# A change to a kernel

A Trainium2 kernel in Tile for eight cores. Each change is traced through the code before it is run; then its result is given, and at the end why.

## The inputs

From the reference program:

~~~python
kernel_name = 'mk_seq_preln_d1_jaxref_r8_8da034'
_drawn_inputs = setup_float32
def setup_float32(seed: int=0):
    np.random.seed(seed)
    _w = jnp.asarray
    def _L0_attn_setup():
        import jax, jax.numpy as jnp
        import numpy as np
        import math
        NUM_HEADS = 8
        EMB = 128
        HEAD_DIM = 128
        B, T = (1, 512)
        def sinusoidal_pe(T, d, dtype=jnp.float32):
            pos = jnp.arange(T, dtype=dtype)[:, None]
            inv_freq = jnp.exp(-math.log(10000.0) * jnp.arange(0, d, 2, dtype=dtype) / d)
            ang = pos * inv_freq[None, :]
            pe = jnp.zeros((T, d), dtype=dtype)
            pe = pe.at[:, 0::2].set(jnp.sin(ang))
            pe = pe.at[:, 1::2].set(jnp.cos(ang))
            return pe
        key = jax.random.key(0)
        ks = jax.random.split(key, 6)
        s = lambda fan_in: 1.0 / math.sqrt(fan_in)
        x = jax.random.normal(ks[0], (B, T, EMB), dtype=jnp.float32)
        Wq = jax.random.normal(ks[1], (EMB, NUM_HEADS * HEAD_DIM), dtype=jnp.float32) * s(EMB)
        bq = jax.random.normal(ks[2], (NUM_HEADS * HEAD_DIM,), dtype=jnp.float32) * s(EMB)
        Wkv = jax.random.normal(ks[3], (EMB, 2 * HEAD_DIM), dtype=jnp.float32) * s(EMB)
        bkv = jax.random.normal(ks[4], (2 * HEAD_DIM,), dtype=jnp.float32) * s(EMB)
        Wo = jax.random.normal(ks[5], (NUM_HEADS * HEAD_DIM, EMB), dtype=jnp.float32) * s(NUM_HEADS * HEAD_DIM)
        return {'x': x, 'Wq': Wq, 'bq': bq, 'Wkv': Wkv, 'bkv': bkv, 'Wo': Wo}
    _L0_attn_in = _L0_attn_setup()
    def _L0_ffn_setup():
        import jax, jax.numpy as jnp
        import numpy as np
        NUM_EXPERTS_TOTAL = 9
        TOP_K = 2
        key = jax.random.key(0)
        k0, k1, k2, k3, k4 = jax.random.split(key, 5)
        B, S, H, I = (2, 256, 128, 352)
        E = NUM_EXPERTS_TOTAL
        x = jax.random.normal(k0, (B, S, H), dtype=jnp.float32)
        Wr = jax.random.normal(k1, (H, E), dtype=jnp.float32) * 0.02
        Wg = jax.random.normal(k2, (E, H, I), dtype=jnp.float32) * 0.02
        Wu = jax.random.normal(k3, (E, H, I), dtype=jnp.float32) * 0.02
        Wd = jax.random.normal(k4, (E, I, H), dtype=jnp.float32) * 0.02
        return {'x': x, 'Wr': Wr, 'Wg': Wg, 'Wu': Wu, 'Wd': Wd}
    _L0_ffn_in = _L0_ffn_setup()
    _d = {'L0_attn_x': _L0_attn_in['x'], 'L0_attn_Wq': _L0_attn_in['Wq'], 'L0_attn_bq': _L0_attn_in['bq'], 'L0_attn_Wkv': _L0_attn_in['Wkv'], 'L0_attn_bkv': _L0_attn_in['bkv'], 'L0_attn_Wo': _L0_attn_in['Wo'], 'L0_ffn_Wr': _L0_ffn_in['Wr'], 'L0_ffn_Wg': _L0_ffn_in['Wg'], 'L0_ffn_Wu': _L0_ffn_in['Wu'], 'L0_ffn_Wd': _L0_ffn_in['Wd']}
    _x0 = _d['L0_attn_x']
    _d['L0_attn_x'] = jax.random.normal(jax.random.fold_in(jax.random.key(0), 1), (8, 512, 128), dtype=_x0.dtype)
    del _x0
    return _d
def setup_float32(seed=0):
    import zlib
    import numpy as np
    out = dict(_drawn_inputs(seed))
    spreads = {}
    factors = {'L0_attn_bq': 2.984,
     'L0_ffn_Wr': 8.0,
     'L0_ffn_Wg': 8.0,
     'L0_ffn_Wu': 8.0,
     'L0_ffn_Wd': 8.0}
    for name, (base, spread) in spreads.items():
        noise = np.random.default_rng([zlib.crc32(name.encode()), seed]).standard_normal(out[name].shape)
        drawn = base * np.exp(spread * noise) if base else spread * noise
        out[name] = jnp.asarray(drawn.astype(out[name].dtype))
    for name, factor in factors.items():
        out[name] = (out[name] * factor).astype(out[name].dtype)
    return out
def setup_inputs():
    return {k: jnp.asarray(v).astype(jnp.bfloat16) for k, v in setup_float32(0).items()}
~~~

## The kernel

This version passes the check below.

~~~python
import math
from contextlib import ExitStack
import numpy as np
import concourse.bass as bass
from concourse import mybir
F32 = mybir.dt.float32
I32 = mybir.dt.int32
BF = mybir.dt.bfloat16
FH = mybir.dt.float16
ACT = mybir.ActivationFunctionType
ALU = mybir.AluOpType
AX = mybir.AxisListType
T, E, H, NE, I = 512, 128, 8, 9, 352
NT = T // 128
SCALE = 1.0 / math.sqrt(128)
SHIFT = 6.0
ORDER = [0, 1, 2, 3]
LAG = 4
NG = 28
MC = NG // 4
FULL = [(e, k) for e in range(NE) for k in range(2)]
MIXED = [(None, c) for c in range(MC)]
GROUPS = [FULL[n:n + 3] for n in range(0, 15, 3)] + [MIXED[0:3], MIXED[3:6], MIXED[6:] + FULL[15:17], FULL[17:]]
NGRP = len(GROUPS)
SLOW = 2
HDELAY = 1.1
GORDER = [[0, 1, 2, 3, 4, 5, 6, 7, 8]] * 3 + [[0, 5, 1, 6, 2, 7, 3, 4, 8]]
OFFLOAD = ((0, 1), (1, 1), (2, 1), (3, 1), (0, 3), (1, 3), (2, 3), (3, 3))
NWARM = 10
PEB = (0,1,2)
R_HI = 64.0
R_LO = 2.0 ** -24
def input_shard_spec():
    return {"L0_attn_x": (("core_a", "core_b", "hbm"), None, None)}
def _pe_table():
    pos = np.arange(T, dtype=np.float64)[:, None]
    f = np.exp(-math.log(10000.0) * np.arange(0, E, 2, dtype=np.float64) / E)
    pe = np.zeros((T, E), np.float64)
    pe[:, 0::2] = np.sin(pos * f)
    pe[:, 1::2] = np.cos(pos * f)
    return np.ascontiguousarray(pe.T).astype(np.float16)
class Flow:
    def __init__(self):
        self.t = 0.0
        self.n = 0
        self.scale = 1.0
        self.due = []
    def at(self, delay, fn, cost=0.0):
        self.n += 1
        self.due.append((self.t + delay * self.scale, self.n, fn, cost))
        self.due.sort(key=lambda d: d[:2])
    def step(self):
        when, _, fn, cost = self.due.pop(0)
        fn()
        self.t += cost
    def main(self, cost, fn):
        while self.due and self.due[0][0] <= self.t:
            self.step()
        fn()
        self.t += cost
def kernel(tc, ins, outs):
    nc = tc.nc
    x, out = ins["L0_attn_x"], outs[0]
    Wq, bq, Wkv, bkv, Wo = (ins["L0_attn_" + n] for n in ("Wq", "bq", "Wkv", "bkv", "Wo"))
    Wr, Wg, Wu, Wd = (ins["L0_ffn_" + n] for n in ("Wr", "Wg", "Wu", "Wd"))
    ident_d = nc.inline_tensor(np.eye(128, dtype=np.float16), "ident")
    pe_d = nc.inline_tensor(_pe_table(), "pet")
    sel = np.zeros((128, NE, 128), np.float16)
    for e in range(NE):
        sel[e, e, :] = 1
    sel_d = nc.inline_tensor(sel, "sel")
    with ExitStack() as st:
        cp = st.enter_context(tc.sbuf_pool(name="const", bufs=1))
        sp = st.enter_context(tc.sbuf_pool(name="small", bufs=4))
        wp = st.enter_context(tc.sbuf_pool(name="work", bufs=4))
        nc.scalar.preload_act_table_set("exp_and_others")
        xt = cp.tile([128, NT, E], BF, name="xt")
        xr = x[0].rearrange("(t p) e -> p t e", p=128)
        nc.sync.dma_start(out=xt[:, 0:2], in_=xr[:, 0:2])
        nc.scalar.dma_start(out=xt[:, 2:4], in_=xr[:, 2:4])
        ident = cp.tile([128, 128], FH, name="identt")
        nc.sync.dma_start(out=ident[:], in_=ident_d[:, :])
        wkv = cp.tile([128, 256], BF, name="wkv")
        nc.scalar.dma_start(out=wkv[:], in_=Wkv[:, :])
        wq = cp.tile([128, 1024], BF, name="wq")
        nc.sync.dma_start(out=wq[:], in_=Wq[:, :])
        brow = cp.tile([10, 128], BF, name="brow")
        nc.scalar.dma_start(out=brow[0:8, :], in_=bq.rearrange("(h d) -> h d", d=128))
        nc.sync.dma_start(out=brow[8:10, :], in_=bkv.rearrange("(h d) -> h d", d=128))
        pet = cp.tile([128, T], FH, name="pett")
        nc.scalar.dma_start(out=pet[:], in_=pe_d[:, :])
        wo = cp.tile([128, H, E], BF, name="wo")
        nc.sync.dma_start(out=wo[:], in_=Wo.rearrange("(h d) e -> d h e", d=128))
        wr = cp.tile([128, NE], BF, name="wr")
        nc.sync.dma_start(out=wr[:], in_=Wr[:, :])
        wrh = cp.tile([128, NE], BF, name="wrh")
        selt = cp.tile([128, NE, 128], FH, name="selt")
        nc.sync.dma_start(out=selt[:], in_=sel_d[:, :, :])
        wg = cp.tile([128, NE, 256], BF, name="wg")
        wu = cp.tile([128, NE, 256], BF, name="wu")
        wd = cp.tile([128, NE, 2, E], BF, name="wd")
        wgm = cp.tile([128, NG, 32], BF, name="wgm")
        wum = cp.tile([128, NG, 32], BF, name="wum")
        wdm = cp.tile([128, MC, E], BF, name="wdm")
        for e0 in range(0, NE, 3):
            nc.sync.dma_start(out=wg[:, e0:e0 + 3, :], in_=Wg[e0:e0 + 3, :, 0:256].rearrange("e h i -> h e i"))
            nc.sync.dma_start(out=wu[:, e0:e0 + 3, :], in_=Wu[e0:e0 + 3, :, 0:256].rearrange("e h i -> h e i"))
        nc.sync.dma_start(out=wd[:, :, 0, :], in_=Wd[:, 0:128, :].rearrange("e i h -> i e h"))
        nc.sync.dma_start(out=wd[:, :, 1, :], in_=Wd[:, 128:256, :].rearrange("e i h -> i e h"))
        for m, W in ((wgm, Wg), (wum, Wu)):
            nc.sync.dma_start(out=m[:, 0:27, :].rearrange("p (e j) i -> p e (j i)", j=3), in_=W[:, :, 256:352].rearrange("e h i -> h e i"))
        pieces = []
        for r in range(4):
            lo = 96 * r
            while lo < 96 * (r + 1):
                hi = min(96 * (r + 1), (lo // 128 + 1) * 128)
                pieces.append((lo, hi, r, (NE - r + 3) // 4))
                lo = hi
        for lo, hi, r, ne in pieces:
            nc.sync.dma_start(out=wdm[lo % 128:lo % 128 + hi - lo, lo // 128::3, :][:, 0:ne, :],
                              in_=Wd[r::4, 256 + lo - 96 * r:256 + hi - 96 * r, :].rearrange("e i h -> i e h"))
        warm = cp.tile([128, 512], BF, name="warm")
        nc.vector.memset(warm[:], 0.0)
        ones = cp.tile([128, 1], F32, name="ones")
        nc.vector.memset(ones[:], 1.0)
        mhalf = cp.tile([128, 4], F32, name="mhalf")
        nc.gpsimd.memset(mhalf[:], -0.5)
        vwo = cp.tile([128, NT, H, 129], FH, name="vwo")
        nc.vector.memset(vwo[:, :, :, 128:129], 1.0)
        nc.vector.memset(wgm[:, 27, :], 0.0)
        nc.vector.memset(wum[:, 27, :], 0.0)
        nc.vector.memset(wdm[96:128, MC - 1, :], 0.0)
        cwT = cp.tile([128, T], FH, name="cwT")
        nc.vector.memset(cwT[:], 0.0)
        def rstd(var, n):
            ve = sp.tile([128, n], F32, name="bve%d" % n)
            nc.vector.tensor_scalar(ve[:], var, 1e-5, None, op0=ALU.add)
            rs = sp.tile([128, n], F32, name="brs%d" % n)
            nc.gpsimd.tensor_tensor(rs[:], ve[:], mhalf[:, 0:n], op=ALU.pow)
            return rs
        xn = cp.tile([128, NT, E], FH, name="xn")
        xnT = cp.tile([128, T], FH, name="xnT")
        kT = cp.tile([128, T], FH, name="kT")
        vT = cp.tile([128, T], FH, name="vT")
        qT = cp.tile([128, H, T], FH, name="qT")
        bT = cp.tile([128, 10], F32, name="bT")
        identb = cp.tile([128, 128], BF, name="identb")
        x1p = cp.tile([128, NT, E], F32, name="x1p")
        x2 = cp.tile([128, NT, E], FH, name="x2")
        x2T = cp.tile([128, T], FH, name="x2T")
        lrec = cp.tile([128, NT, H], F32, name="lrec")
        cw = cp.tile([128, NT, NE], FH, name="cw")
        of = cp.tile([128, NT, E], BF, name="of")
        every = cp.tile([128, NT, 8, E], BF, name="every")
        pp = st.enter_context(tc.psum_pool(name="ps", bufs=1))
        TAGS = {"mm": 3, "po0": 1, "po1": 1, "po2": 1, "ch": 2}
        def bank(tag, name, dt=F32):
            return pp.tile([128, 512 if dt == F32 else 1024], dt, name=name, tag=tag, bufs=TAGS[tag])
        fl = Flow()
        eng = mybir.EngineType
        first = ExitStack()
        first.enter_context(tc.manual_schedule(engines={eng.Activation, eng.DVE}))
        pwm = bank("mm", "pwm")
        for _ in range(NWARM):
            nc.tensor.matmul(pwm[:], warm[:, 0:128], warm[:], start=True, stop=True)
        def ln1_stats(g):
            mv = sp.tile([128, 2, 2], F32, name="bmv")
            sts = [sp.tile([128, 6], F32, name="bst") for _ in range(2)]
            for j in range(2):
                nc.vector.bn_stats(sts[j][:], xt[:, 2 * g + j, :])
            for j in range(2):
                nc.vector.bn_aggr(mv[:, j, :], sts[j][:])
            return mv, rstd(mv[:, :, 1], 2)
        def ln1_norm(g, mv, rs):
            for j in range(2):
                nc.vector.tensor_scalar(xn[:, 2 * g + j, :], xt[:, 2 * g + j, :], mv[:, j, 0:1], rs[:, j:j + 1],
                                        op0=ALU.subtract, op1=ALU.mult)
            pt = bank("ch", "pt", FH)
            for j in range(2):
                nc.tensor.transpose(pt[:, j * 128:(j + 1) * 128], xn[:, 2 * g + j, :], ident[:])
            if g == 0:
                nc.scalar.copy(xnT[:, 0:256], pt[:, 0:256])
                nc.vector.tensor_copy(identb[:], ident[:])
                pb = bank("po2", "pb", BF)
                nc.tensor.transpose(pb[:, 0:10], brow[:], identb[0:10, 0:10])
                return pb
            nc.vector.tensor_copy(xnT[:, 256:512], pt[:, 0:256])
        st0 = ln1_stats(0)
        st1 = ln1_stats(1)
        pb = ln1_norm(0, *st0)
        ln1_norm(1, *st1)
        nc.vector.tensor_copy(bT[:], pb[:, 0:10])
        def kproj(tag):
            pk = bank(tag, "pk")
            nc.tensor.matmul(pk[:], wkv[:, 0:128], xnT[:], start=True, stop=True)
            nc.vector.scalar_tensor_tensor(kT[:], pk[:], bT[:, 8:9], pet[:], op0=ALU.add, op1=ALU.add)
        def vproj(tag):
            pv = bank(tag, "pv")
            nc.tensor.matmul(pv[:], wkv[:, 128:256], xnT[:], start=True, stop=True)
            nc.vector.tensor_scalar(vT[:], pv[:], bT[:, 9:10], None, op0=ALU.add)
        def qproj(h, tag):
            pq = bank(tag, "pq")
            if h in (1, 4, 6):
                nc.tensor.matmul(pq[:], wq[:, h * 128:(h + 1) * 128], xnT[:], start=True, stop=True)
                nc.vector.scalar_tensor_tensor(qT[:, h, :], pq[:], bT[:, h:h + 1], pet[:], op0=ALU.add, op1=ALU.add)
            else:
                nc.tensor.matmul(pq[:], wq[:, h * 128:(h + 1) * 128], xnT[:], start=True, stop=False)
                nc.tensor.matmul(pq[:], ident[:], pet[:], start=False, stop=True)
                nc.scalar.activation(qT[:, h, :], pq[:], ACT.Identity, bias=bT[:, h:h + 1])
        def vwoproj(t, hh, tag, on_act):
            pw = bank(tag, "pw")
            nc.tensor.matmul(pw[:], vT[:, t * 128:(t + 1) * 128],
                             wo[:, hh * 4:hh * 4 + 4, :].rearrange("p h e -> p (h e)"), start=True, stop=True)
            (nc.scalar.copy if on_act else nc.vector.tensor_copy)(
                vwo[:, t, hh * 4:hh * 4 + 4, 0:128], pw[:].rearrange("p (h e) -> p h e", e=128))
        pTs, pos = {}, {}
        def score(i, hh, kt):
            ps = bank("mm", "ps")
            pT = wp.tile([128, 4, 128], FH, name="pT", bufs=9)
            pTs[i, hh, kt] = pT
            nc.tensor.matmul(ps[:], kT[:, kt * 128:(kt + 1) * 128],
                             qT[:, hh * 4:hh * 4 + 4, i * 128:(i + 1) * 128], start=True, stop=True)
            nc.scalar.activation(pT[:].rearrange("p h q -> p (h q)"), ps[:], ACT.Exp, bias=-SHIFT, scale=SCALE)
            if kt == i:
                nc.gpsimd.affine_select(pT[:], pT[:], pattern=[[0, 4], [1, 128]], compare_op=ALU.is_ge,
                                        fill=0.0, base=0, channel_multiplier=-1)
        def pv(i, hh, kt, first, last):
            if i not in pos:
                pos[i] = [bank("po%d" % b, "po%d" % b) for b in range(3)]
            po, pT = pos[i], pTs.pop((i, hh, kt))
            for h in range(hh * 4, hh * 4 + 4):
                c = (h % 3) * 129
                nc.tensor.matmul(po[h // 3][:, c:c + 129], pT[:, h - hh * 4, :], vwo[:, kt, h, :],
                                 start=(first and h % 3 == 0), stop=last, skip_group_check=True)
        osc = cp.tile([128, NT, H, E], FH, name="osc")
        def norm(i, parts, on_act=(), between=None):
            v = [pos[i][b][:, 0:387].rearrange("p (h c) -> p h c", c=129)[:, 0:min(3, H - 3 * b), :] for b in range(3)]
            for b in parts:
                nc.vector.reciprocal(lrec[:, i, b * 3:b * 3 + v[b].shape[1]], v[b][:, :, 128])
            if between:
                between()
            for b in parts:
                n = v[b].shape[1]
                if b in on_act:
                    for h in range(n):
                        nc.scalar.activation(osc[:, i, b * 3 + h, :], v[b][:, h, 0:128], ACT.Copy,
                                             scale=lrec[:, i, b * 3 + h:b * 3 + h + 1])
                else:
                    nc.vector.tensor_tensor(osc[:, i, b * 3:b * 3 + n, :], v[b][:, :, 0:128],
                                            lrec[:, i, b * 3:b * 3 + n].unsqueeze(2).to_broadcast([128, n, 128]), op=ALU.mult)
        chained, active, settled = set(), set(), set()
        cwd = nc.dram_tensor("cwd", [NT, NE, 128], FH)
        cwb = cp.tile([128, NT, NE, 128], FH, name="cwb")
        cwm = cp.tile([128, NT, MC, 128], FH, name="cwm")
        nc.gpsimd.memset(cwm[96:128, :, MC - 1, :], 0.0)
        def spread(i):
            nc.sync.dma_start(out=cwd[i], in_=cwT[0:NE, i * 128:(i + 1) * 128])
            if i not in PEB:
                nc.sync.dma_start(out=cwb[:, i], in_=cwd[i].unsqueeze(0).to_broadcast([128, NE, 128]))
            for lo, hi, r, ne in pieces:
                nc.sync.dma_start(out=cwm[lo % 128:lo % 128 + hi - lo, i, lo // 128::3, :][:, 0:ne, :],
                                  in_=cwd[i, r::4].unsqueeze(0).to_broadcast([hi - lo, ne, 128]))
        def chain(i, delay=1.5):
            q = slice(i * 128, (i + 1) * 128)
            S = {}
            def headsum():
                if len(active) == 2:
                    return fl.at(0.3, headsum, 0.6)
                active.add(i)
                ch = bank("ch", "ch")
                px = S["px"] = ch[:, 0:128]
                S["pt"] = ch[:, 128:192].bitcast(FH)
                S["pl"] = ch[:, 192:192 + NE]
                S["pc"] = ch[0:NE, 256:320].bitcast(FH)
                nc.tensor.matmul(px, identb[:], xt[:, i, :], start=True, stop=False)
                for h in range(H):
                    nc.tensor.matmul(px, ident[:], osc[:, i, h, :], start=False, stop=(h == H - 1))
                fl.at(0.7, stats)
                fl.at(0.8, lambda: nc.scalar.copy(x1p[:, i, :], px))
            def stats():
                stt = sp.tile([128, 6], F32, name="bst")
                nc.vector.bn_stats(stt[:], S["px"])
                S["stt"] = stt
                fl.at(0.25, aggr)
            def aggr():
                mv = S["mv"] = sp.tile([128, 2], F32, name="bmv2")
                nc.vector.bn_aggr(mv[:], S["stt"][:])
                fl.at(0.2, eps)
            def eps():
                S["rs"] = rstd(S["mv"][:, 1:2], 1)
                fl.at(0.75, normx)
            def normx():
                nc.vector.tensor_scalar(x2[:, i, :], S["px"], S["mv"][:, 0:1], S["rs"][:],
                                        op0=ALU.subtract, op1=ALU.mult)
                fl.at(0.45, tr, 0.07)
            def tr():
                nc.tensor.transpose(S["pt"], x2[:, i, :], ident[:])
                fl.at(0.2, trc)
            def trc():
                nc.vector.tensor_copy(x2T[:, q], S["pt"])
                settled.add(i)
                fl.at(0.35, logits, 0.02)
            def logits():
                settled.discard(i)
                nc.tensor.matmul(S["pl"], x2T[:, q], wrh[:], start=True, stop=True)
                fl.at(0.2, top2)
            def top2():
                pl = S["pl"]
                mx = S["mx"] = sp.tile([128, 8], F32, name="mx")
                nc.vector.max(mx[:], pl)
                th = S["th"] = sp.tile([128, 1], F32, name="th")
                fl.at(0.2, ranks)
            def ranks():
                pl, mx = S["pl"], S["mx"]
                nc.scalar.activation(S["th"][:], mx[:, 1:2], ACT.Tanh, scale=-1.0, bias=mx[:, 0:1])
                m2 = S["m2"] = sp.tile([128, NE], F32, name="m2")
                nc.vector.tensor_scalar(m2[:], pl, mx[:, 1:2], 0.5, op0=ALU.is_ge, op1=ALU.mult)
                fl.at(0.25, ranks2)
            def ranks2():
                pl, mx, m2 = S["pl"], S["mx"], S["m2"]
                m1 = S["m1"] = sp.tile([128, NE], F32, name="m1")
                nc.vector.scalar_tensor_tensor(m1[:], pl, mx[:, 0:1], m2[:], op0=ALU.is_ge, op1=ALU.subtract)
                fl.at(0.25, weights)
            def weights():
                nc.vector.scalar_tensor_tensor(cw[:, i, :], S["m1"][:], S["th"][:], S["m2"][:], op0=ALU.mult, op1=ALU.add)
                fl.at(0.35, cwt, 0.07)
            def cwt():
                nc.tensor.transpose(S["pc"], cw[:, i, :], ident[:])
                fl.at(0.2, cwc)
            def cwc():
                nc.vector.tensor_copy(cwT[0:NE, q], S["pc"])
                if i != 1:
                    spread(i)
                chained.add(i)
                settled.add(i)
                active.remove(i)
            fl.at(delay, headsum, 0.6)
        flag = cp.tile([1, 1], I32, name="flag")
        def check():
            a = sp.tile([128, NT * H], F32, name="inlo")
            b = sp.tile([128, NT * H], F32, name="inhi")
            cnt = sp.tile([128, 1], F32, name="cnt")
            r = lrec[:].rearrange("p t h -> p (t h)")
            nc.vector.tensor_scalar(a[:], r, R_LO, None, op0=ALU.is_ge)
            nc.vector.scalar_tensor_tensor(b[:], r, R_HI, a[:], op0=ALU.is_le, op1=ALU.mult, accum_out=cnt[:])
            def total():
                pf = bank("mm", "pf")
                nc.tensor.matmul(pf[0:1, 0:1], cnt[:], ones[:], start=True, stop=True)
                fl.at(0.2, lambda: nc.vector.tensor_scalar(flag[:], pf[0:1, 0:1], 128.0 * NT * H, None, op0=ALU.is_lt))
            fl.at(0.5, total, 0.1)
        units = []
        for i in ORDER:
            for hh in range(2):
                s = [(i, hh, kt) for kt in range(i, -1, -1)]
                units.append((s, s if i == 0 else [s[1], s[0]] + s[2:]))
        S = [u for s, _ in units for u in s]
        S.insert(3, S.pop(1))
        P = []
        for _, p in units:
            for n, u in enumerate(p):
                P.append((u, n == 0, n == len(p) - 1))
        def emit_pv():
            (i, hh, kt), first, last = P.pop(0)
            fl.main(0.27, lambda: pv(i, hh, kt, first, last))
            if last:
                if hh == 0:
                    fl.at(0.15, lambda: norm(i, (0,)))
                else:
                    if i < NT - 1:
                        fl.at(0.15, lambda: norm(i, (1, 2), (2,) if i in (1, 2) else ()))
                        if i < 2:
                            chain(i)
                    else:
                        fl.at(0.15, lambda: norm(i, (1, 2), between=check))
        def emit_s():
            if S:
                u = S.pop(0)
                fl.main(0.263, lambda: score(*u))
        xss, hds, pouts = {}, {}, {}
        gb = [0]
        def bcast(i, e0, again=False):
            if e0 == 0 and not again:
                xss[i] = wp.tile([128, NE, 128], FH, name="xs", bufs=2)
            pbc = bank("mm", "pbc")
            for e in range(e0, e0 + 3):
                nc.tensor.matmul(pbc[:, (e - e0) * 128:(e - e0 + 1) * 128], selt[:, e, :], cwT[:, i * 128:(i + 1) * 128],
                                 start=(e == e0), stop=True, skip_group_check=True)
            at = (lambda _, fn: fn()) if again else fl.at
            at(0.35, lambda: nc.vector.tensor_tensor(
                xss[i][:, e0:e0 + 3, :], pbc[:, 0:384].rearrange("p (e t) -> p e t", t=128),
                x2T[:, i * 128:(i + 1) * 128].unsqueeze(1).to_broadcast([128, 3, 128]), op=ALU.mult))
        def scale(i, again=False):
            if not again:
                xss[i] = wp.tile([128, NE, 128], FH, name="xs", bufs=2)
            nc.vector.tensor_tensor(xss[i][:], cwb[:, i], x2T[:, i * 128:(i + 1) * 128].unsqueeze(1).to_broadcast([128, NE, 128]),
                                    op=ALU.mult)
        kproj("mm")
        qproj(0, "po0")
        qproj(1, "mm")
        qproj(2, "po1")
        qproj(3, "po2")
        vproj("ch")
        emit_s()
        vwoproj(0, 0, "ch", False)
        qproj(4, "po0")
        qproj(5, "po1")
        emit_s()
        qproj(6, "po2")
        qproj(7, "ch")
        emit_s()
        vwoproj(0, 1, "ch", False)
        emit_s()
        vw = {0: (1, 0, False), 1: (1, 1, True), 3: (2, 0, True), 4: (2, 1, False), 8: (3, 0, True), 10: (3, 1, False)}
        npv = 0
        while P:
            if npv in vw:
                t, hh, on_act = vw[npv]
                fl.main(0.27, lambda: vwoproj(t, hh, "mm" if t > 1 else "ch", on_act))
            if npv == 7:
                nc.vector.tensor_scalar(wrh[:], wr[:], 0.5, None, op0=ALU.mult)
            npv += 1
            emit_s()
            emit_pv()
            if P and P[0][0] in ((3, 0, 0), (3, 1, 2), (3, 1, 3)):
                while 0 not in chained:
                    fl.step()
                fl.main(0.2, lambda: bcast(0, ((3, 0, 0), (3, 1, 2), (3, 1, 3)).index(P[0][0]) * 3))
        nc.scalar.preload_act_table_set("silu_and_others")
        fl.scale = 1.0
        wgc = wgm[:].rearrange("p (c s) i -> p c (s i)", c=MC)
        wuc = wum[:].rearrange("p (c s) i -> p c (s i)", c=MC)
        waiting = set()
        def gateup(i, g, again=False):
            pg = bank("po%d" % ((gb[0] - 1) % 2) if gb[0] and not again else "mm", "pg")
            gb[0] += not again
            pu = bank("mm", "pu")
            x2c = x2T[:, i * 128:(i + 1) * 128]
            n = len(GROUPS[g])
            mixed = sum(e is None for e, _ in GROUPS[g])
            for c, (e, k) in enumerate(GROUPS[g]):
                nc.tensor.matmul(pg[:, c * 128:(c + 1) * 128], wgc[:, k] if e is None else wg[:, e, k * 128:(k + 1) * 128], x2c,
                                 start=(c == 0), stop=True, skip_group_check=True)
            for c, (e, k) in enumerate(GROUPS[g]):
                nc.tensor.matmul(pu[:, c * 128:(c + 1) * 128], wuc[:, k] if e is None else wu[:, e, k * 128:(k + 1) * 128],
                                 x2c if e is None else xss[i][:, e, :], start=(c == 0), stop=True, skip_group_check=True)
            sg = wp.tile([128, 384], BF, name="sg", bufs=6)
            nc.scalar.activation(sg[:, 0:n * 128], pg[:, 0:n * 128], ACT.Silu)
            if not again:
                hds[i, g] = wp.tile([128, 384], BF, name="hd", bufs=11)
            hd = hds[i, g]
            def reweight():
                if mixed:
                    k = GROUPS[g][0][1]
                    nc.gpsimd.tensor_tensor(hd[:, 0:mixed * 128], hd[:, 0:mixed * 128],
                                            cwm[:, i, k:k + mixed].rearrange("p c t -> p (c t)"), op=ALU.mult)
            def product():
                nc.vector.tensor_mul(hd[:, 0:n * 128], sg[:, 0:n * 128], pu[:, 0:n * 128])
                reweight()
                waiting.discard((i, g))
            if again:
                product()
            elif (i, g) in OFFLOAD:
                uc = wp.tile([128, 384], BF, name="uc")
                nc.scalar.copy(uc[:, 0:n * 128], pu[:, 0:n * 128])
                nc.gpsimd.tensor_tensor(hd[:, 0:n * 128], sg[:, 0:n * 128], uc[:, 0:n * 128], op=ALU.mult)
                reweight()
            else:
                waiting.add((i, g))
                fl.at(HDELAY, product)
        emitted = {i: 0 for i in ORDER}
        def down(i, g):
            k = ORDER.index(i)
            if emitted[i] == 0:
                while k % 2 and len(active) == 2:
                    fl.step()
                pouts[i] = bank("ch" if k % 2 else "po2", "pout")
            while (i, g) in waiting:
                fl.step()
            hd = hds.pop((i, g))
            po = pouts[i][:, 0:128]
            first, last = emitted[i] == 0, emitted[i] == NGRP - 1
            emitted[i] += 1
            for c, (e, m) in enumerate(GROUPS[g]):
                nc.tensor.matmul(po, hd[:, c * 128:(c + 1) * 128], wdm[:, m, :] if e is None else wd[:, e, m, :],
                                 start=(first and c == 0), stop=(last and c == len(GROUPS[g]) - 1), skip_group_check=True)
            if last:
                fl.at(0.3, lambda: done(i, k, po))
        def done(i, k, po):
            nc.vector.tensor_add(of[:, i, :], po, x1p[:, i, :])
            cc.remote_dma_broadcast_einops(every[:, i], of[:, i, :], remote_sem=cc.sems[k], repeat="R (a b) f -> S (R a) b f", sizes={"a": 16})
        def exact():
            mask = cp.tile([128, 896], F32, name="mask")
            nc.gpsimd.memset(mask[:], 0.0)
            nc.gpsimd.affine_select(mask[:], mask[:], pattern=[[-1, 896]], compare_op=ALU.is_ge, fill=-1e30,
                                    base=384, channel_multiplier=1)
            ebase = cp.tile([128, 512], F32, name="ebase")
            nc.gpsimd.memset(ebase[:], math.e)
            with tc.For_i(0, NT) as i:
                with tc.For_i(0, H) as h:
                    ps = bank("mm", "fs")
                    nc.tensor.matmul(ps[:], qT[:, bass.ds(h, 1), bass.ds(i * 128, 128)].rearrange("p h q -> p (h q)"), kT[:],
                                     start=True, stop=True)
                    sm = wp.tile([128, 512], F32, name="fsm", bufs=1)
                    nc.vector.scalar_tensor_tensor(sm[:], ps[:], SCALE, mask[:, bass.ds(384 - i * 128, 512)], op0=ALU.mult, op1=ALU.add)
                    mx = sp.tile([128, 1], F32, name="fmx")
                    nc.vector.tensor_reduce(mx[:], sm[:], AX.X, ALU.max)
                    nc.vector.tensor_scalar(sm[:], sm[:], mx[:], None, op0=ALU.subtract)
                    pr = wp.tile([128, 512], F32, name="fpr", bufs=1)
                    nc.gpsimd.tensor_tensor(pr[:], ebase[:], sm[:], op=ALU.pow)
                    l = sp.tile([128, 1], F32, name="fl")
                    nc.vector.tensor_reduce(l[:], pr[:], AX.X, ALU.add)
                    r = sp.tile([128, 1], F32, name="fr")
                    nc.vector.reciprocal(r[:], l[:])
                    ph = wp.tile([128, 512], FH, name="fph", bufs=1)
                    nc.vector.tensor_copy(ph[:], pr[:])
                    pt = bank("ch", "fpt", FH)
                    for kt in range(NT):
                        nc.tensor.transpose(pt[:, kt * 128:(kt + 1) * 128], ph[:, kt * 128:(kt + 1) * 128], ident[:])
                    pts = wp.tile([128, 512], FH, name="fpts", bufs=1)
                    nc.vector.tensor_copy(pts[:], pt[:, 0:512])
                    po = bank("mm", "fo")
                    for kt in range(NT):
                        nc.tensor.matmul(po[:, 0:128], pts[:, kt * 128:(kt + 1) * 128],
                                         vwo[:, kt, bass.ds(h, 1), 0:128].rearrange("p h e -> p (h e)"),
                                         start=(kt == 0), stop=(kt == NT - 1))
                    nc.vector.tensor_scalar(osc[:, bass.ds(i, 1), bass.ds(h, 1), :].rearrange("p t h e -> p (t h e)"), po[:, 0:128], r[:], None, op0=ALU.mult)
                ch = bank("ch", "fch")
                px, pt, pl, pc = ch[:, 0:128], ch[:, 128:192].bitcast(FH), ch[:, 192:192 + NE], ch[0:NE, 256:320].bitcast(FH)
                nc.tensor.matmul(px, identb[:], xt[:, bass.ds(i, 1), :].rearrange("p t e -> p (t e)"), start=True, stop=False)
                for h in range(H):
                    nc.tensor.matmul(px, ident[:], osc[:, bass.ds(i, 1), h, :].rearrange("p t e -> p (t e)"), start=False, stop=(h == H - 1))
                nc.vector.tensor_copy(x1p[:, bass.ds(i, 1), :].rearrange("p t e -> p (t e)"), px)
                stt = sp.tile([128, 6], F32, name="bst")
                nc.vector.bn_stats(stt[:], px)
                mv = sp.tile([128, 2], F32, name="bmv2")
                nc.vector.bn_aggr(mv[:], stt[:])
                rs = rstd(mv[:, 1:2], 1)
                xf = wp.tile([128, E], FH, name="fx2", bufs=1)
                nc.vector.tensor_scalar(xf[:], px, mv[:, 0:1], rs[:], op0=ALU.subtract, op1=ALU.mult)
                nc.tensor.transpose(pt, xf[:], ident[:])
                xi = wp.tile([128, E], FH, name="fx2T", bufs=1)
                nc.vector.tensor_copy(xi[:], pt)
                nc.vector.tensor_copy(x2T[:, bass.ds(i * 128, 128)], xi[:])
                nc.tensor.matmul(pl, xi[:], wrh[:], start=True, stop=True)
                mx = sp.tile([128, 8], F32, name="mx")
                nc.vector.max(mx[:], pl)
                th = sp.tile([128, 1], F32, name="th")
                nc.scalar.activation(th[:], mx[:, 1:2], ACT.Tanh, scale=-1.0, bias=mx[:, 0:1])
                m2 = sp.tile([128, NE], F32, name="m2")
                nc.vector.tensor_scalar(m2[:], pl, mx[:, 1:2], 0.5, op0=ALU.is_ge, op1=ALU.mult)
                m1 = sp.tile([128, NE], F32, name="m1")
                nc.vector.scalar_tensor_tensor(m1[:], pl, mx[:, 0:1], m2[:], op0=ALU.is_ge, op1=ALU.subtract)
                cf = sp.tile([128, NE], FH, name="fcw")
                nc.vector.scalar_tensor_tensor(cf[:], m1[:], th[:], m2[:], op0=ALU.mult, op1=ALU.add)
                nc.tensor.transpose(pc, cf[:], ident[:])
                nc.vector.tensor_copy(cwT[0:NE, bass.ds(i * 128, 128)], pc)
            spread(0)
            for e0 in range(0, NE, 3):
                bcast(0, e0, True)
            for g in range(LAG):
                gateup(ORDER[0], GORDER[0][g], True)
        steps = [(i, g) for i in ORDER for g in GORDER[i]]
        for n in range(LAG):
            fl.main(0.4, lambda: gateup(*steps[n]))
        while fl.due:
            fl.step()
        unsafe = nc.values_load(flag[0:1, 0:1], min_val=0, max_val=1, engines=mybir.ALL_ENGINES)
        with tc.If(unsafe > 0, preferred_fallthrough_block=False):
            exact()
        first.close()
        st.enter_context(tc.manual_schedule(engines={eng.PE, eng.Activation, eng.DVE}))
        spread(1)
        chain(2, 0.1)
        chain(3, 2.5)
        with tc.collective(replica_groups=[list(range(8))], shared_outs=[every[:]], sems=NT) as cc:
            def slow(i, g):
                return (i, g) in OFFLOAD or GROUPS[g][0][0] is None
            todo = sorted(range(len(steps)), key=lambda n: n + LAG + (SLOW if slow(*steps[n]) else 0))
            for n in range(LAG, len(steps) + LAG + SLOW):
                if n < len(steps):
                    i, g = steps[n]
                    k = ORDER.index(i)
                    fl.main(0.066 * 2 * len(GROUPS[g]), lambda: gateup(i, g))
                    m = GORDER[i].index(g)
                    if k + 1 < NT and m in (5, 6, 7):
                        while ORDER[k + 1] not in chained:
                            fl.step()
                        if i + 1 in PEB:
                            fl.main(0.2, lambda: bcast(i + 1, (m - 5) * 3))
                        elif m == 6:
                            scale(i + 1)
                while todo and n >= todo[0] + LAG + (SLOW if slow(*steps[todo[0]]) else 0):
                    i, g = steps[todo.pop(0)]
                    fl.main(0.066 * len(GROUPS[g]), lambda: down(i, g))
            while fl.due:
                fl.step()
            for k, i in enumerate(ORDER):
                cc.wait_inc(cc.sems[k], 16, acquire=[every[:, i]])
                nc.sync.dma_start(out=out[:, i * 128:(i + 1) * 128, :].rearrange("r (a b) e -> r a (b e)", a=16), in_=every[:, i].rearrange("p b e -> p (b e)"))
~~~

## The check

Each version is built for the chip and then run in the instruction-level simulator with its race detector on. The run must end, and the outputs must be finite and agree with the reference within bounds. A version can fail by a data race, a semaphore race, a deadlock, NaN or inf, wrong values, a read of memory that it has not written, or a refusal by the build. The simulator fills memory that was never written with NaN and refuses most reads of bytes that still belong to an earlier tile. Tile gives a tile its slot at its first write; tiles of one tag take their slots in the order in which the code first writes them, while other ready work may be reordered; a deadlock over slots is found when the kernel is built.

## Change 1, to the kernel above

~~~diff
--- before.py
+++ after.py
@@ -426,7 +426,7 @@
                     fl.step()
                 fl.main(0.2, lambda: bcast(0, ((3, 0, 0), (3, 1, 2), (3, 1, 3)).index(P[0][0]) * 3))
         nc.scalar.preload_act_table_set("silu_and_others")
-        fl.scale = 1.0
+        fl.scale = 1.4
         wgc = wgm[:].rearrange("p (c s) i -> p c (s i)", c=MC)
         wuc = wum[:].rearrange("p (c s) i -> p c (s i)", c=MC)
         waiting = set()
~~~

### Trace

1. The diff has one hunk. `fl.scale = 1.0` becomes `fl.scale = 1.4` after the Silu preload. Every later `fl.at` delay is stretched 1.4 times, so the emission order of deferred callbacks moves. No shape, address, tag or semaphore is edited. Affected: `product` (1.1 becomes 1.54), `bcast` multiplies (0.35 becomes 0.49), stages of chains 2 and 3, `check`/`total`, `done` (0.42). Tags concerned: mm (3 banks), ch (2), po0–po2, and work tags hd (11), sg (6), xs (2).

2. Does a reader get emitted before its deferred writer? `down` has `while (i, g) in waiting: fl.step()`, so hd is written first. `while ORDER[k + 1] not in chained: fl.step()` guards cwT and x2T for `bcast`. For xs, experts 6–8 come from the third `bcast` at m=7. Their first reader is group 4 of the next block, with five gateups in between, against 0.49 of delay. Experts 0–5 are earlier still. This closes.

3. First phase, with the last pv at t=0. gateup 0 runs at 0.27 and gateup 1 at 0.67, after `norm(3, (1,2))` due 0.42 (queued before the change), so po1 is read before its reuse by gateup 2. `check` runs there, and `total` is due 1.37. gateup 2 runs at 1.07; `total` then precedes gateup 3 at 1.57. The mm tiles in order are pg0, pu0, pu1, pu2, pf, pu3. pg0 and pu1 are released by ScalarE; pu3 can wait for product 0 (due 1.81). VectorE's order is product 0, flag, product 2, none needing pu3. `while fl.due` empties the queue before `values_load(flag...)`, so flag is written.

4. Second phase: PE, ACT and DVE follow program order. Could a fourth mm tile wait for a DVE product queued behind a DVE instruction needing later PE work? That would be a cycle. Times restart at 0 with n=4.
- n=4: pu4, product due 1.54; chain 2's headsum is emitted at 0.396.
- n=5 at 1.194: product due 2.734. Product 4 is emitted, then pbc at 1.59.
- n=6 at 1.79: pu5, pbc, pu6 are live, three banks. At 2.186 the first multiply is emitted, then the second pbc.
- n=7 at 2.584: pu5, pu6 and pbc live, so pu7 is a fourth tile. The next DVE entries are the multiply (2.676) and product 5 (2.734). Both need only PE work already ahead of pu7, so a bank frees.
- n=8 at 3.378: product 6 comes first; three live.

5. Middle trips with chain stages. At n=9–12, gateup 1 and 3 of block 1 are in `OFFLOAD`, freeing pu through ACT, so mm holds at most two or three. Trc and top2 therefore never sit behind a stuck pu. At n=13, `down(1,0)` finds `active` = {2, 3} and steps: ranks2, done(0), weights, tr3, trc3, cwt2, cwc2. That ends with 2 removed from `active`, so the loop terminates and pout takes the ch bank just read out. chained now holds 2.
- n=14–16 repeat step 4: at n=16 (8.984) pu16 is fourth, released by the multiply due 9.076 or product 14 at 9.114. ranks2 of chain 3 follows and needs no new PE work.
- n=17–18 hold three. cwt3 is emitted at 10.5 and cwc3 by n=20, with mm at no more than three. `active` empties before block 3 asks for a ch bank.

6. Last trips. Block 3 uses `scale(3)` at n=24, direct DVE work whose cwb came from `spread(3)` near n=20. n=26 has the short group of cost 0.132, so n=27 at 15.13 finds pu24–26 live; product 24, due 15.15, is next on DVE. n=28 and n=29 likewise wait for products 25 and 26. Could `done(2)` slip before such a product while depending on a `down` behind the stuck pu? It comes 0.42 after its `down`; the awaited product is due within about 0.2 of the gateup, so it precedes.

7. Other slots. Roughly seven hd tiles live against 11; about three sg tiles await product against 6. xs block 2 reuses block 0's slot after its last gateup. po2 passes from block 0 to block 2 after done(0). Pending pout and x1p copies precede `done`; the remote sends and their semaphore counts are untouched, and `while fl.due` runs before the waits.

8. Space is unchanged, and no operand changes. The riskiest access is the fourth mm tile at n=7 and n=16; the multiply already next on VectorE, fed by an earlier pbc, closes it. The forecast is a pass, with a residual doubt over slot cycles in the hand-run timing.

Verdict before the run: it passes the check (chance of passing: 90 in 100).

### Result

The version deadlocked.

~~~text
concourse.bass_interp.DeadlockException: Deadlock detected!
Tile pu_1334 (needed by I-1338, InstMatmult from kernel.py::444) is waiting for a slot of tag 'mm' of pool 'ps' (bufs=3); all of that tag's slots are held by pu_1295, pu_1305, pu_1321.
If the tiles on a line above must be live at the same time, raise bufs= for their tag or give some of them another tag.
Core 0, ins I-1339, InstMatmult from kernel.py::444 deadlocked waiting for instruction I-1338, InstMatmult from kernel.py::444 to start in instruction I-1339
Core 0, ins I-1340, InstMatmult from kernel.py::444 deadlocked waiting for instruction I-1338, InstMatmult from kernel.py::444 to start in instruction I-1340
Core 0, ins I-1345, InstTensorCopy from kernel.py::464 deadlocked waiting for instruction I-1338, InstMatmult from kernel.py::444 to complete in instruction I-1345
Core 0, ins I-1345, InstTensorCopy from kernel.py::464 deadlocked waiting for instruction I-1340, InstMatmult from kernel.py::444 to complete in instruction I-1345
Core 0, ins I-1346, InstTensorTensor from kernel.py::465 deadlocked waiting for instruction I-1345, InstTensorCopy from kernel.py::464 to complete in instruction I-1346
Core 0, ins I-1347, InstTensorTensor from kernel.py::457 deadlocked waiting for instruction I-1346, InstTensorTensor from kernel.py::465 to start in instruction I-1347
Core 0, ins I-1348, InstMatmult from kernel.py::484 deadlocked waiting for instruction I-1340, InstMatmult from kernel.py::444 to start in instruction I-1348
Core 0, ins I-1349, InstMatmult from kernel.py::484 deadlocked waiting for instruction I-
~~~

## Trying a fix

pu_1334, first written by I-1338, belongs to gateup(3, 1) at n=29; pu_1295, pu_1305 and pu_1321 are those of n=26, 27 and 28. This gateup is in OFFLOAD: its copy I-1345 feeds the GpSimd product I-1346, the first write of its hd. Product 26, I-1347, comes later in the code and first-writes another hd, so it must wait for I-1346 to start; yet only it frees pu_1295. That closes the cycle. Recounted, n=29 begins at 16.118 and product 26 is due 14.798 + 1.54 = 16.338; the scale of 1.4 set this off. A repair must emit one awaited product before the offloaded group. A guard in gateup covers all OFFLOAD pairs and keeps the delays. The message's last line is cut.

~~~diff
--- before.py
+++ after.py
@@ -432,4 +432,6 @@
         waiting = set()
         def gateup(i, g, again=False):
+            while (i, g) in OFFLOAD and len(waiting) > 2:
+                fl.step()
             pg = bank("po%d" % ((gb[0] - 1) % 2) if gb[0] and not again else "mm", "pg")
             gb[0] += not again
~~~

At n=29 the guard emits product 26 before hd of (3, 1) is written, so pu_1295 is freed by work already ahead. By recount n=33 has only products 31 and 32 pending, and earlier OFFLOAD calls have at most two, so the guard acts once. In exact() waiting is empty, so nothing is stepped inside the If. Space and semaphore counts stay. The remaining doubt is a later slot cycle in block 3 that the first one hid. Chance of passing: 91 in 100.

The patched version passed the check.

The pass confirms that emitting product 26 before gateup 29 ends the cycle; that the guard acts only there is recount, and the version was not run on a chip. The patch cures the fault for the check and keeps 1.4, giving up one product's full delay. "A repair must emit one awaited product" is too strong: from the code, a separate `hd` tag for `OFFLOAD` groups should break the same edge.

## Why change 1 failed

The deciding rule is the stated slot rule: tiles of one tag are first written in code order, across engines too. Before the change, product 26 was due 1.1 after its gateup, ahead of the 1.32 that `Flow` advances up to n=29, so its `hd` write came first in the code. The margin was 0.22 of modelled time.

On a chip. The build stops while the instructions are being ordered, so no program exists and nothing reaches a chip.

The trace in hindsight. Step 6 reached the exact gateup and passed it: "n=28 and n=29 likewise wait for products 25 and 26." It treated n=29 like n=27 and n=28 and did not look up the group in `GORDER[3]`, which is `[0, 5, 1, ...]`.

Step 7 counted `hd` slots, "Roughly seven hd tiles live against 11", but not the order of first writes in that tag. Step 4's question covered only VectorE instructions queued ahead that need later PE work, and so left out this edge. Step 5 considered `OFFLOAD` only as something that frees `pu` through ScalarE, never as something that blocks.

Step 3 made the same mistake without harm: `(0, 3)` is in `OFFLOAD` and its `hd` is first written before that of product 0, so pu3 could not have waited for product 0. The flag read frees pf for it; that read is due at 1.75, ahead of product 0 at 1.81, not after it as the step says. Step 8 then named n=7 and n=16 as the riskiest gateups, where the stuck group is not in `OFFLOAD`, and left out n=29.

To carry over. When a change delays deferred work, recount the live tiles of each scarce tag at every gateup. Where they fill it, check whether the stuck group's own output tag must be first written before the tile of the instruction that would free a slot, even on another engine.
